# A change to a kernel

A Trainium2 kernel in raw Bass. Each change is traced through the code before it is run; then its result is given, and at the end why.

## The inputs

From the reference program:

~~~python
kernel_name = 'mk_metaformer_d2_conv_nchw128_r2_4f5443'
~~~

The reference program's inputs, by name, type and shape:

~~~text
x: float32 [16, 64, 36, 100]
L0_conv_w_d: float32 [64, 64, 1, 9]
L0_conv_w_u: float32 [64, 64, 1, 9]
L0_conv_w_r: float32 [64, 64, 9, 1]
L0_conv_w_l: float32 [64, 64, 9, 1]
L0_ffn_gate_w: float32 [32, 64]
L0_ffn_gate_b: float32 [32]
L0_ffn_weight1: float32 [32, 65, 256]
L0_ffn_weight2: float32 [32, 257, 64]
L1_conv_w_d: float32 [64, 64, 1, 9]
L1_conv_w_u: float32 [64, 64, 1, 9]
L1_conv_w_r: float32 [64, 64, 9, 1]
L1_conv_w_l: float32 [64, 64, 9, 1]
L1_ffn_W: float32 [64, 64]
L1_ffn_V: float32 [64, 64]
L1_ffn_gamma: float32 [64]
L1_ffn_beta: float32 [64]
~~~

## The kernel

This version passes the check below. Parts that the changes do not touch are left out, as marked.

~~~python
import concourse.bass as bass
from concourse import mybir
from contextlib import ExitStack
B, C, H, W = 16, 64, 36, 100
HB = B // 2
S = H * W
HP, WP = H // 2, W // 2
SLOT = S // 2
HALF = (HB + 1) * SLOT
KT = 9
OFFS = (0, -2, -1, 1, 2)
NO = len(OFFS)
CH_ROWS = 4
CH = CH_ROWS * W
NCH = H // CH_ROWS
RING = 3
E, D1, HID, D2, TOPK = 32, C + 1, 256, 257, 8
NG = 4
TC = 120
NTC = S // TC
EDGE = 2
SPLIT_TAPS = 2 * 2 * NO * 128
SPLIT_LINES = 4 * HB * (WP + 2 * EDGE)
SEG = 30
BODY = 4
EPS_C, EPS_T, EPS_BN = 1e-6, 1e-5, 1e-5
GONE = -3e38
def metaformer(nc, x, conv_w, gate_w, gate_b, weight1, weight2, rnn_w, rnn_v, gamma, beta, out, t_dram, x1_dram, x2_dram):
    fp32, fp32r = mybir.dt.float32, mybir.dt.float32r
    ALU = mybir.AluOpType
    ACT = mybir.ActivationFunctionType
    ds = bass.ds
    with ExitStack() as ctx:
        def sb(name, shape):
            return ctx.enter_context(nc.sbuf_tensor(name, shape, fp32))
        def sem(name):
            return ctx.enter_context(nc.semaphore(name))
        img = sb("img", [128, 2 * HALF])
        with nc.sbuf_tensor("split", [128, SPLIT_TAPS + SPLIT_LINES], fp32r) as split:
            pass
        xl = sb("xl", [128, 2 * S])
        ring = sb("ring", [128, RING * CH])
        sq = sb("sq", [128, 2 * CH])
        sums = sb("sums", [128, RING * CH])
        rparts = ctx.enter_context(nc.sbuf_tensor("rparts", [128, 2 * CH], fp32r))
        rstd = sb("rstd", [128, CH])
        pick = sb("pick", [128, 254])
        spread = ctx.enter_context(nc.sbuf_tensor("spread", [128, 5 * 128], fp32r))
        taps = sb("taps", [128, 4 * NO * 128])
        tt = sums[0:TC, 0:RING * 384]
        tt_pool = sq[:, 0:128]
        pooled_bns = sb("pooled_bns", [128, B * E])
        pooled = pooled_bns[0:D1, :]
        bns = pooled_bns[:, 0:NG * 2 * NCH * 6]
        ident = sb("ident", [128, 128])
        centre = sb("centre", [128, 128])
        average = sq[:, 0:128]
        gate_lhg = sb("gate_lhg", [128, 2 * 128])
        gate = gate_lhg[:, :]
# ... lines 60 to 73 left out
        PS = [ctx.enter_context(nc.psum_tensor(f"ps{i}", [128, 512], fp32)) for i in range(8)]
        def half(buf, h):
            return buf[h * 64:(h + 1) * 64]
        wraw = xl[:, 0:2 * C * KT]
        wt = xl[0:64, 2 * C * KT:2 * C * KT + 2 * KT * 128].rearrange("p (a k s o) -> p a k s o", a=2, k=KT, s=2)
        hidden = xl[:, S + 1024:S + 2048]
        outt = xl[0:64, S + 2048:S + 2560]
        yb = xl[0:65, 0:BODY * SEG * B].rearrange("p (s b t) -> p s b t", s=BODY, b=B)
        x2b = xl[0:64, 1920:3840].rearrange("p (b t) -> p b t", b=B)
        ob = xl[0:64, 3840:5760].rearrange("p (b t) -> p b t", b=B)
        wsc = [xl[:, 5760 + h * 64:5824 + h * 64] for h in range(2)]
        wrow = xl[0:64, 5888:5952]
        taps_part = [split[:, p * 2 * NO * 128:(p + 1) * 2 * NO * 128] for p in range(2)]
        def split_line(h, part):
            n = HB * (WP + 2 * EDGE)
            a = SPLIT_TAPS + (2 * h + part) * n
            return split[:, a:a + n].rearrange("p (b j) -> p b j", b=HB)
        def line_pairs(h, part, d=0):
            return split_line(h, part)[:, :, EDGE + d:EDGE + d + WP]
        slots = img[:, :].rearrange("p (z b t) -> p z b t", z=2, b=HB + 1)
        lh = slots[:, 0, 1, 0:2 * NG * 128]
        def w1_at(e):
            if e < 28:
                return slots[0:D1, 0, 1 + 2 * (e // 7), (e % 7) * HID:(e % 7 + 1) * HID]
            b, a = (3, e - 28) if e < 31 else (5, 0)
            return slots[0:D1, 1, b, 16 * C + a * HID:16 * C + (a + 1) * HID]
        def w2_at(c, e):
            return slots[:, 1, 1 + 2 * (2 * c + e // 16), (e % 16) * C:(e % 16 + 1) * C]
        def b2_at(e, n=1):
            if e % 16 < 12:
                b, a = (7, 1)[e // 16], 16 * C + (e % 16) * C
            else:
                b, a = 5, 16 * C + HID + (e // 16) * 4 * C + (e % 16 - 12) * C
            return slots[0:1, 1, b, a:a + n * C]
        setup_dma, consts, gate_t, gate_ready = sem("setup_dma"), sem("consts"), sem("gate_t"), sem("gate_ready")
        centre_ready, pick_ready, spread_ready = sem("centre_ready"), sem("pick_ready"), sem("spread_ready")
        wdma, wtr, wcp, taps_ready = ([sem(f"{n}{l}") for l in range(2)] for n in ("wdma", "wtr", "wcp", "taps_ready"))
        class Norm:
            def __init__(self, n):
# ... lines 113 to 117 left out
                if n in (1, 3):
                    self.copied = sem(f"ln{n}_copied")
                    self.taken = sem(f"ln{n}_taken")
                self.centred = sem(f"ln{n}_centred")
                self.squared = sem(f"ln{n}_squared")
                self.var = sem(f"ln{n}_var")
                self.kept = sem(f"ln{n}_kept")
                self.std = sem(f"ln{n}_std")
                self.inverse = sem(f"ln{n}_inverse")
# ... lines 127 to 152 left out
        SPREAD = (PS[4], PS[7])
        STEPS = [H - 1, H - 2, W - 1, W - 2]
        LINES0 = [1, H, 2 * H - 1, 2 * H + W - 2]
        STEPS0 = [0, H - 1, 2 * H - 3, 2 * H + W - 4]
        LINES = 2 * H + 2 * W - 4
        assert LINES == LINES0[3] + STEPS[3]
        def nat(t):
            v = t if len(t.shape) == 3 else t.rearrange("b c h w -> b c (h w)")
            return v.rearrange("(h b) c t -> h c b t", h=2)
        def nat_all(t):
            return t.rearrange("b c t -> c b t")
        def rows_view(p, h):
            return img[p[0]:p[1], h * HALF:(h + 1) * HALF].rearrange("p (b r j) -> p b r j", r=H, j=WP)
        def cols_view(p, h):
            return img[p[0]:p[1], h * HALF:(h + 1) * HALF].rearrange("p (b r j) -> p b r j", r=W, j=HP)
        LOW, HIGH, ALL = (0, 64), (64, 128), (0, 128)
        SIDE = (LOW, HIGH)
        def shape_of(k):
            rows = k < 2
            view, n, pairs = (rows_view, H, WP) if rows else (cols_view, W, HP)
            if k % 2 == 0:
                return view, int(rows), (lambda s: s), (lambda s: s + 1), pairs
            return view, int(rows), (lambda s: s * -1 + (n - 1)), (lambda s: s * -1 + (n - 2)), pairs
        def each_step(eng, k, step):
            n, first = STEPS[k], sum(STEPS[:k])
            with eng.Fori(0, n // 2) as j:
                for u in range(2):
                    step(j * 2 + u, [PS[2 * ((first + u) % 2) + h] for h in range(2)])
            if n % 2:
                step(n - 1, [PS[2 * (first % 2) + h] for h in range(2)])
        SRC = [nat(x), nat(x), nat(t_dram), nat(x1_dram)]
        DST = [None, nat(t_dram), nat(x1_dram), nat(x2_dram)]
        EPS = [EPS_C, EPS_T, EPS_C, EPS_T]
        N2 = 2 * NCH
        def index(u, k):
            g, d, v = u
            return g * N2 + (d * N2 + v * NCH + k)
        def ring_use(u, k):
            g, d, v = u
            return g * (N2 // RING) + (d * N2 + v * NCH + k) // RING
        def units_before(u):
            g, d, v = u
            return g * 2 + (2 * d + v)
        def batch(i, u):
            g, d, v = u
            return g * 2 + (2 * d + v) if i != 2 else g * -2 + (HB - 1 - 2 * d - v)
        SCALE = NCH + 4
        def behind(n, lag, units):
            k, j = n - lag, 0
            while k < 0:
                k, j = k + NCH, j + 1
            return units[j], k, (units + (None,))[j + 1]
        def pipeline(eng, i, phase, ending=None):
            if i == 1:
# ... lines 207 to 221 left out
        def stat_rows(v, k):
            return 2 * v + k % 2, 2 * (k // 2)
        def token_pieces(k):
            a, b = k * CH, (k + 1) * CH
            if b <= SLOT:
                return [(0, 0, a, CH)]
            if a >= SLOT:
                return [(0, 1, a - SLOT, CH)]
            return [(0, 0, a, SLOT - a), (SLOT - a, 1, 0, b - SLOT)]
        def slot_tokens(z, b, a, m):
            return slots[:, z, ds(b, 1), a:a + m].rearrange("p b t -> p (b t)")
        def whole(b):
            return slots[:, :, ds(b, 1), :].rearrange("p z b t -> p z (b t)")
        spare = slots[:, :, HB, :]
        def own(eng):
            eng.sem_inc(passed, 1)
        NIT = S // (BODY * SEG)
        HIT = NIT // 2
        block = ctx.enter_context(nc.Block())
        def sp_norm(sp, i, meanwhile=None):
            st = ln[i]
            def turn(g, final=False):
# ... lines 244 to 246 left out
                def chunk(t, n):
                    v, k = n // NCH, n % NCH
                    return t[:, :, ds(at[v], 1), k * CH:(k + 1) * CH].rearrange("h c b t -> h c (b t)")
                for n in range(N2):
                    r = n % RING
                    if DST[i] is None:
                        sp.wait_ge(st.centred, g * N2 + (n + 1))
                        own(sp)
                    else:
# ... lines 256 to 270 left out
        def load_w1(sp, e0, n):
            slot = slots[0:D1, 0, 1 + 2 * (e0 // 7), 0:n * HID] if e0 < 28 else slots[0:D1, 1, 3 if n > 1 else 5, 16 * C:16 * C + n * HID]
            sp.dma_start(slot.rearrange("p (e h) -> p e h", e=n),
                         weight1[e0:e0 + n].rearrange("e d h -> d e h")).then_inc(ew_dma, 16)
        def load_b2(sp, e0, n):
            sp.dma_start(b2_at(e0, n).rearrange("p (e o) -> p e o", e=n),
                         weight2[e0:e0 + n, HID:D2, :].rearrange("e p o -> p e o")).then_inc(ew_dma, 16)
        def load_w2(sp, part):
            c, e0 = part // 2, 16 * (part % 2)
            sp.dma_start(slots[:, 1, 1 + 2 * part, 0:16 * C].rearrange("p (e o) -> p e o", e=16),
                         weight2[e0:e0 + 16, c * 128:(c + 1) * 128, :].rearrange("e p o -> p e o")).then_inc(ew_dma, 16)
# ... lines 282 to 294 left out
        def sp_taps(sp, l):
            for q in range(4):
                sp.dma_start(half(wraw, q % 2)[:, (q // 2) * C * KT:(q // 2 + 1) * C * KT],
                             conv_w[4 * l + q].rearrange("o i a b -> o (i a b)")).then_inc(wdma[l], 16)
        @block.sync
        def _(sp):
            sp.dma_start(graw[:, :], gate_w).then_inc(setup_dma, 16)
            for q in range(4):
                sp.dma_start(gbias[q * E:(q + 1) * E, :], gate_b.rearrange("(e a) -> e a", a=1)).then_inc(setup_dma, 16)
            sp_taps(sp, 0)
            sp.dma_start(wraw_r[:, 0:64], rnn_w).then_inc(rdma, 16)
            sp.dma_start(wraw_r[:, 64:128], rnn_v).then_inc(rdma, 16)
            sp.dma_start(gb[:, 0:1], gamma.rearrange("(e a) -> e a", a=1)).then_inc(rdma, 16)
            sp.dma_start(gb[:, 1:2], beta.rearrange("(e a) -> e a", a=1)).then_inc(rdma, 16)
            sp_norm(sp, 0)
            sp_norm(sp, 1, meanwhile=lambda: early_weights(sp))
            sp.wait_ge(pool_read, NG)
            sp_taps(sp, 1)
            sp_norm(sp, 2)
            sp_norm(sp, 3)
            sp.wait_ge(rnn_ready, 1)
            with sp.Fori(0, NIT) as i:
                sp.dma_start(x2b, nat_all(x2_dram)[:, :, ds(i * (BODY * SEG), BODY * SEG)]).then_inc(x2_in, 16)
                sp.wait_ge(added, i * BODY + 2 * BODY)
                sp.dma_start(nat_all(out.rearrange("b c h w -> b c (h w)"))[:, :, ds(i * (BODY * SEG), BODY * SEG)],
                             ob).then_inc(out_st, 16)
            sp.wait_ge(out_st, 16 * (NIT + 1))
        @block.gpsimd
        def _(pool):
            done = [0]
            def alone(ins):
                done[0] += 1
                ins.then_inc(pool_done, 1)
                pool.wait_ge(pool_done, done[0])
            for buf, value in ((ident, 0.0), (average, 0.0), (fold, 0.0), (gate, 0.0), (wbd, 0.0), (taps, 0.0), (ones, 1.0),
                               (pooled, 1.0)):
                alone(pool.memset(buf[:, :], value))
            for n, value in enumerate(EPS + [EPS_BN]):
                alone(pool.memset(eps[:, n:n + 1], value))
            for h in range(2):
                alone(pool.memset(half(average, h)[:, h * 64:(h + 1) * 64], 1.0 / C))
            for base in (0, 64, -64):
                alone(pool.affine_select(out=fold[:, :], in_=fold[:, :], compare_op=ALU.not_equal, fill=0.5, base=base,
                                         pattern=[[-1, 128]], channel_multiplier=1))
            pool.affine_select(out=ident[:, :], in_=ident[:, :], compare_op=ALU.not_equal, fill=1.0, base=0,
                               pattern=[[-1, 128]], channel_multiplier=1).then_inc(consts, 1)
            alone(pool.memset(pick[:, :], 0.0))
            for h in range(2):
                alone(pool.memset(half(pick, h)[:, 126 + h:127 + h], 1.0 / C))
            ones_at = sums[:, 0:5 * 128]
            alone(pool.memset(ones_at, 0.0))
            pool.sem_inc(pick_ready, 1)
            for v in range(2):
                for k in range(NCH):
                    for h in range(2):
                        q, p = stat_rows(v, k)
                        part = ones_at[:, p * 64 + h * 64:p * 64 + (h + 1) * 64]
                        alone(pool.affine_select(out=part, in_=part, compare_op=ALU.not_equal, fill=1.0, base=-(32 * q + p + h),
                                                 pattern=[[0, 64]], channel_multiplier=1))
            pool.tensor_copy(spread[:, :], ones_at).then_inc(spread_ready, 1)
            with pool.Fori(0, NG) as g:
                pool.wait_ge(prob_ready, g * 2 + 2)
                own(pool)
                pool.tensor_copy(whole(2 * g), spare).then_inc(prob_saved, 1)
            pool.wait_ge(eo_mm, 1)
            pool.memset(lh, 0.0).then_inc(lh_zero, 1)
            pool.wait_ge(lh_ready, 1)
            pool.tensor_copy(lhg[:, :], lh[:, (NG - 1) * 256:NG * 256]).then_inc(lhg_ready, 1)
            with pool.Fori(0, NG - 1) as g:
                pool.wait_ge(ln[2].summed, g * N2 + N2)
                own(pool)
                pool.tensor_copy(lhg[:, :], lh[:, ds(g * -256 + (NG - 2) * 256, 256)]).then_inc(lhg_ready, 1)
        def pe_taps(pe, l):
            pe.wait_ge(wdma[l], 64)
            wk = wraw.rearrange("p (a i k) -> p a k i", a=2, k=KT)
            for a in range(2):
                for k in range(KT):
                    if a == 1 and k % 4 == 0:
                        pe.wait_ge(wcp[l], k // 4 + 1)
                    last = pe.transpose(PS[4 + k // 4][0:64, (k % 4) * 128:(k % 4 + 1) * 128], wk[:, a, k, :], ident[:, :])
                    if k % 4 == 3 or k == KT - 1:
                        last.then_inc(wtr[l], 1)
        def pe_norm(pe, i, before=None, after=None, ending=None):
            st = ln[i]
            source = sums if DST[i] is not None else ring
            def phase(units):
                for n in range(NCH):
                    u, k, prev = behind(n, 0, units)
                    if u:
                        r = k % RING
                        if before:
                            for m in ((0, 1) if k == 0 else (k + 1,)):
                                if m < NCH:
                                    before(u, m)
                        if i == 0:
                            pe.wait_ge(st.loaded[r], (ring_use(u, k) + 1) * 16)
                        else:
                            pe.wait_ge(st.summed, index(u, k + 1))
                        if k >= RING or prev:
                            pe.wait_ge(st.kept, index(u, k - RING + 1))
                        pe.matmul(PS[r][:, 0:CH], centre[:, :], source[:, r * CH:(r + 1) * CH], start=True, stop=True
                                  ).then_inc(st.centred, 1)
                    u, k, prev = behind(n, SCALE, units)
                    if u:
                        q, p = stat_rows(u[2], k)
                        if k == 0:
                            pe.wait_ge(st.rstd, units_before(u) + 1)
                        if k >= 2 or prev:
                            pe.wait_ge(st.normed, index(u, k - 1))
                        for part in range(2):
                            last = pe.matmul(SPREAD[(u[2] * NCH + k) % 2][:, 0:CH], spread[32 * q:32 * q + 32, p * 64:p * 64 + 128],
                                             rparts[32 * q:32 * q + 32, part * CH:(part + 1) * CH],
                                             start=(part == 0), stop=(part == 1))
                        last.then_inc(st.spread, 1)
                    u, k, prev = behind(n, 3, units)
                    if u:
                        q, p = stat_rows(u[2], k)
                        c0 = 126 - 32 * (q % 2) - p
                        j = (u[2] * NCH + k) % 2
                        pe.wait_ge(st.squared, index(u, k + 1))
                        pe.matmul(PS[3][u[2] * 64:(u[2] + 1) * 64, 0:CH], pick[:, c0:c0 + 64], sq[:, j * CH:(j + 1) * CH],
                                  start=(k == 0), stop=(k == NCH - 1)).then_inc(st.var, 1)
                    u, k, prev = behind(n, SCALE + 2, units)
                    if u and after:
                        after(u, k, prev)
            pipeline(pe, i, phase, ending)
        def pe_rows(pe, l, k):
            def step(s, banks):
                for h in range(2):
                    acc = banks[h][:, 0:HB * WP].rearrange("p (b j) -> p b j", b=HB)
                    def products(tap_part, line_part):
                        for d in OFFS:
                            t0 = (k * NO + d + 2) * 128
                            ins = pe.matmul(acc, taps_part[tap_part][:, t0:t0 + 128], line_pairs(h, line_part, d),
                                            start=(tap_part == line_part == 0 and d == OFFS[0]),
                                            stop=(line_part == 1 and d == OFFS[-1]))
                        return ins
                    pe.wait_ge(hi[l][h], s + LINES0[k])
                    products(0, 0)
                    products(1, 0)
                    pe.wait_ge(lo[l][h], s + LINES0[k])
                    products(0, 1).then_inc(conv[l][h], 1)
            each_step(pe, k, step)
        def pe_columns(pe, l, k):
            view, s0, src, _, pairs = shape_of(k)
            with pe.Fori(0, STEPS[k]) as s:
                at = pe.snap(src(s))
                for h in range(2):
                    acc = PS[h][:, 0:HB * pairs].rearrange("p (b j) -> p b j", b=HB)
                    v = view(ALL, h)
                    pe.wait_ge(state[l][h], s + LINES0[k])
                    for n, d in enumerate(OFFS):
                        lo, hi = max(0, -d), min(pairs, pairs - d)
                        last = pe.matmul(acc[:, :, lo:hi], taps[:, (k * NO + d + 2) * 128:(k * NO + d + 3) * 128],
                                         v[:, s0:s0 + HB, ds(at, 1), lo + d:hi + d].rearrange("p b r j -> p b (r j)"),
                                         start=(n == 0), stop=(n == NO - 1))
                    last.then_inc(conv[l][h], 1)
        def pe_layer(pe, l):
            pe.wait_ge(taps_lo[l], 1)
            pe_rows(pe, l, 0)
            pe_rows(pe, l, 1)
            pe_columns(pe, l, 2)
            pe_columns(pe, l, 3)
        def logits(pe, u, k, prev):
            g, _, v = u
            if v == 0:
                return
            if k >= 2:
                pe.wait_ge(ln[1].taken, g * NCH + (k - 1))
            pe.wait_ge(ln[1].normed, index(u, k + 1))
            for v in range(2):
                last = pe.matmul(PS[5 + k % 2][:, 0:CH], gate[:, v * 128:(v + 1) * 128],
                                 xl[:, v * S + k * CH:v * S + (k + 1) * CH], start=(v == 0), stop=(v == 1))
            last.then_inc(ln[1].mixed, 1)
        def pooling(pe, g):
            for c in range(NTC + 2):
                if c in (0, NTC // 2):
                    pe.wait_ge(prob_ready, g * 2 + (c // (NTC // 2) + 1))
                    own(pe)
                if c < NTC:
                    bank = PS[5 + c % RING]
                    if c >= RING:
                        pe.wait_ge(tt_ready[(c - RING) % 2], g * (NTC // 2) + ((c - RING) // 2 + 1))
                    pe.transpose(bank[0:TC, 0:128], slots[:, c // (NTC // 2), HB, (c % (NTC // 2)) * TC:(c % (NTC // 2) + 1) * TC], ident[:, :])
                    for v in range(2):
                        last = pe.transpose(bank[0:TC, 128 + v * 128:256 + v * 128],
                                            xl[:, v * S + c * TC:v * S + (c + 1) * TC], ident[:, :])
                    last.then_inc(transposed, 1)
                if c >= 2:
                    m = c - 2
                    pe.wait_ge(tt_ready[m % 2], g * (NTC // 2) + (m // 2 + 1))
                    o = (m % RING) * 384
                    for v in range(2):
                        last = pe.matmul(PS[0][v * 64:(v + 1) * 64, 0:128], tt[:, o + v * 64:o + (v + 1) * 64],
                                         tt[:, o + 128 + v * 128:o + 256 + v * 128], start=(m == 0), stop=(m == NTC - 1))
                    last.then_inc(pool_mm, 1)
            pe.wait_ge(pool_kept, g + 1)
            own(pe)
            pe.transpose(PS[1][:, 0:128], tt_pool, ident[:, :]).then_inc(pool_tr, 1)
            pe.wait_ge(pool_read, g + 1)
        def mixture(pe, u, k):
            g, d, v = u
            n = v * NCH + k
            if n == 0:
                pe.wait_ge(lhg_ready, g + (d + 1))
            if n >= 2:
                pe.wait_ge(ln[2].summed, index(u, k - 1))
            for o, z, a, m in token_pieces(k):
                last = pe.matmul(PS[5 + n % 2][:, o:o + m], lhg[:, (1 - v) * 128:(2 - v) * 128],
                                 slot_tokens(z, g * -2 + (HB - 2 - 2 * d), a, m), start=True, stop=True)
            last.then_inc(ln[2].mixed, 1)
        def rnn_input(pe, u, k, prev):
            n = u[2] * NCH + k
            if k >= 2 or prev:
                pe.wait_ge(ln[3].taken, index(u, k - 1))
            pe.wait_ge(ln[3].normed, index(u, k + 1))
            for o, z, a, m in token_pieces(k):
                last = pe.matmul(PS[5 + n % 2][:, o:o + m], wbd[:, :], slot_tokens(z, batch(3, u), a, m), start=True, stop=True)
            last.then_inc(ln[3].mixed, 1)
        def fill_input(pe, bank, h, z, t0, s, c0, w, first):
            acc = PS[bank][0:64, 0:SEG * B].rearrange("p (t b) -> p b t", b=B)
            images = img[:, :].rearrange("p (z n) -> p z n", z=2)[:, ds(z, 1), s * SEG:s * SEG + HB * SLOT]
            tok = images.rearrange("p z (b t) -> p (z b) t", b=HB)[:, :, ds(t0 + c0, w)]
            pe.matmul(acc[:, h * HB:(h + 1) * HB, c0:c0 + w], wsc[h], tok, start=first, stop=True, skip_group_check=True)
        @block.tensor
        def _(pe):
# ... lines 521 to 543 left out
                if e % 16 == 15:
                    last.then_inc(hid_mm, 1)
            pe_taps(pe, 1)
            eo = PS[2][0:64, :].rearrange("p (b e) -> p e b", e=E)
            for e in range(E):
                if e % 16 == 0:
                    pe.wait_ge(hid_act, e // 16 + 1)
                for c in range(2):
                    pe.matmul(eo[:, e, :], w2_at(c, e), hidden[:, e * 32 + c * 16:e * 32 + (c + 1) * 16],
                              start=(c == 0), stop=False)
                last = pe.matmul(eo[:, e, :], b2_at(e), ones[:, 0:B], start=False, stop=True)
            last.then_inc(eo_mm, 1)
            pe.wait_ge(outt_ready, 1)
            for g in range(NG):
                last = pe.transpose(PS[3][:, g * 64:(g + 1) * 64], outt[:, g * 128:(g + 1) * 128], ident[0:64, 0:64])
            last.then_inc(lh_tr, 1)
            pe.wait_ge(wcp[1], 6)
            pe_norm(pe, 2, before=lambda u, k: mixture(pe, u, k))
            pe_layer(pe, 1)
            pe.wait_ge(rnn_w_ready, 1)
            pe_norm(pe, 3, after=lambda *at: rnn_input(pe, *at))
            pe.wait_ge(bn_dve, 1)
            pe.matmul(PS[7][:, 0:1], fold[:, :], bnm[:, 0:1], start=True, stop=True).then_inc(bn_pe, 1)
            pe.wait_ge(bn_dve, 2)
            pe.matmul(PS[7][:, 2:3], fold[:, :], bnm[:, 3:4], start=True, stop=True).then_inc(bn_pe, 1)
            pe.wait_ge(bn_dve, 3)
            pe.transpose(PS[7][0:64, 64:128], wrow, ident[0:64, 0:64])
            pe.transpose(PS[7][0:1, 128:192], bnm[0:64, 8:9], ident[0:64, 0:64]).then_inc(bn_pe, 1)
            pe.wait_ge(rnn_ready, 1)
            with pe.Fori(0, 2) as z:
                for h in range(2):
                    fill_input(pe, 0, h, z, 0, 0, 0, SEG, h == 0)
                with pe.Fori(0, HIT) as j:
                    t0 = j * (BODY * SEG)
                    for s in range(BODY):
                        for t in range(SEG):
                            n = s * SEG + t
                            if n == 0:
                                pe.wait_ge(step_y, BODY * SEG)
                                pe.sem_clear(step_y)
                            else:
                                pe.wait_ge(step_y, n)
                            if t == 0:
                                pe.sem_inc(seg_done, 1)
                            prev = yb[:, s, :, t - 1] if t else yb[:, (s - 1) % BODY, :, SEG - 1]
                            for c in range(2):
                                last = pe.matmul(PS[s % 2][c * 32:(c + 1) * 32, t * B:(t + 1) * B], vt[:, c * 32:(c + 1) * 32],
                                                 prev, start=False, stop=True, skip_group_check=True)
                            last.then_inc(step_mm, 1)
                            if t < 20:
                                fill_input(pe, (s + 1) % 2, t // 10, z, t0, s + 1, (t % 10) * 3, 3, t == 0)
            pe.wait_ge(step_y, BODY * SEG)
            pe.sem_inc(seg_done, 1)
        def split_taps(act, l):
            act.wait_ge(taps_ready[l], 1)
            act.wait_ge(ln[2 * l].normed, NG * N2)
            act.activation(taps_part[0], taps[:, 0:2 * NO * 128], ACT.Copy).then_inc(taps_hi[l], 1)
        def act_relayout(act, l):
            relayout(act, l, 1, lambda o, a: act.activation(o, a, ACT.Copy))
        def relayout(eng, l, h, move):
            eng.wait_ge(state[l][h], LINES0[2] - 1)
            eng.wait_ge(lo[l][h], LINES0[2] - 1)
            eng.sem_inc(relaid[l][h], 1)
            with eng.Fori(0, HB) as b:
                eng.wait_ge(relaid[l][h], b + 1)
                own(eng)
                for hp in range(2):
                    for wp in range(2):
                        dst = cols_view(SIDE[hp], h)[:, ds(b, 1), wp::2, :].rearrange("p b w j -> p (b w) j")
                        src = rows_view(SIDE[wp], h)[:, ds(b + 1, 1), hp::2, :].rearrange("p b r j -> p j (b r)")
                        last = move(dst, src)
                last.then_inc(relaid[l][h], 1)
            eng.wait_ge(relaid[l][h], HB + 1)
            eng.sem_inc(state[l][h], 1)
        def act_norm(act, i, copy=False, ending=None):
            st = ln[i]
            def natural(u, k):
                r = k % RING
                if k >= RING or u[1] or u[2]:
                    act.wait_ge(st.stored[r], ring_use(u, k) * 16)
                    own(act)
                for h in range(2):
                    for hp in range(2):
                        dst = half(sums, h)[:, r * CH:(r + 1) * CH].rearrange("p (r w) -> p r w", w=W)[:, hp::2, :]
                        src = cols_view(SIDE[hp], h)[:, ds(batch(i, u), 1), :, k * (CH_ROWS // 2):(k + 1) * (CH_ROWS // 2)]
                        last = act.activation(dst, src.rearrange("p b w j -> p j (b w)"), ACT.Copy)
                last.then_inc(st.copied, 1)
            def phase(units):
                for n in range(NCH):
                    u, k, prev = behind(n, 0, units)
                    if u and copy:
                        natural(u, k)
                    u, k, prev = behind(n, 2, units)
                    if u:
                        j = (u[2] * NCH + k) % 2
                        act.wait_ge(st.kept, index(u, k + 1))
                        if k >= 2 or prev:
                            act.wait_ge(st.var, index(u, k - 1))
                        act.activation(sq[:, j * CH:(j + 1) * CH], xl[:, u[2] * S + k * CH:u[2] * S + (k + 1) * CH], ACT.Square
                                       ).then_inc(st.squared, 1)
                    u, k, prev = behind(n, 3, units)
                    if u and k == NCH - 1:
                        act.wait_ge(st.var, index(u, NCH))
                        act.activation(half(rstd, u[2]), half(PS[3], u[2])[:, 0:CH], ACT.Sqrt, bias=half(eps, u[2])[:, i:i + 1]
                                       ).then_inc(st.std, 1)
            pipeline(act, i, phase, ending)
        def take_logits(act, g, k):
            act.wait_ge(ln[1].mixed, g * NCH + (k + 1))
            for o, z, a, m in token_pieces(k):
                last = act.activation(spare[:, z, a:a + m], PS[5 + k % 2][:, o:o + m], ACT.Identity, bias=gbias[:, 0:1])
            last.then_inc(ln[1].taken, 1)
        def route(act, g):
            for k in range(NCH):
                take_logits(act, g, k)
            act.activation(warm[:, :], ones[0:1, 0:1], ACT.Exp)
            act.wait_ge(top_found, g + 1)
            own(act)
            act.activation(whole(2 * g), spare, ACT.Exp, bias=stat[:, 0:1], accum_out=stat[:, 1:2]).then_inc(exp_done, 1)
            sums_stored(act, g)
            for c in range(1, NTC, 2):
                take_transposed(act, g, c, lambda o, a: act.activation(o, a, ACT.Copy))
            act.wait_ge(pool_mm, g * NTC + NTC)
            act.activation(tt_pool, PS[0][:, 0:128], ACT.Copy).then_inc(pool_kept, 1)
            act.wait_ge(pool_tr, g + 1)
            for v in range(2):
                for h in range(2):
                    last = act.activation(pooled[0:C, ds(g * 128 + (2 * v + h) * E, E)],
                                          half(PS[1], h)[:, v * 64 + h * E:v * 64 + (h + 1) * E], ACT.Copy)
            last.then_inc(pool_read, 1)
            act.wait_ge(prob_saved, g + 1)
            own(act)
        def sums_stored(eng, g):
            for r in range(RING):
                eng.wait_ge(ln[1].stored[r], g * (16 * N2 // RING) + 16 * N2 // RING)
            own(eng)
        def take_transposed(eng, g, c, move):
            eng.wait_ge(transposed, g * NTC + (c + 1))
            if c >= RING:
                eng.wait_ge(pool_mm, g * NTC + (c - RING + 1))
            move(tt[:, (c % RING) * 384:(c % RING + 1) * 384], PS[5 + c % RING][0:TC, 0:384]).then_inc(tt_ready[c % 2], 1)
        @block.scalar
        def _(act):
            act.wait_ge(setup_dma, 80)
            act.wait_ge(consts, 1)
            act_norm(act, 0)
            split_taps(act, 0)
            act_relayout(act, 0)
            for h in range(2):
                act.wait_ge(state[0][h], LINES)
            act_norm(act, 1, copy=True, ending=lambda g: route(act, g))
            for j in range(2):
                act.wait_ge(hid_mm, j + 1)
                act.activation(hidden[:, j * 512:(j + 1) * 512], PS[j][:, :], ACT.Gelu).then_inc(hid_act, 1)
            act_norm(act, 2)
            split_taps(act, 1)
            act_relayout(act, 1)
            for h in range(2):
                act.wait_ge(state[1][h], LINES)
            for r in range(RING):
                act.wait_ge(ln[2].stored[r], 16 * NG * (N2 // RING))
            act_norm(act, 3, copy=True)
            act.wait_ge(bn_pe, 2)
            act.activation(bnm[0:64, 4:5], PS[7][0:64, 2:3], ACT.Sqrt, bias=eps[0:64, 4:5]).then_inc(bn_std, 1)
            act.wait_ge(rnn_ready, 1)
            act.activation(warm[:, :], ones[0:1, 0:1], ACT.Sigmoid)
            with act.Fori(0, NIT) as i:
                for s in range(BODY):
                    act.wait_ge(added, i * BODY + (s + 1))
                    for t in range(SEG):
                        n = s * SEG + t
                        act.wait_ge(step_mm, n + 1)
                        if n == BODY * SEG - 1:
                            act.sem_clear(step_mm)
                        act.activation(yb[0:64, s, :, t], PS[s % 2][0:64, t * B:(t + 1) * B], ACT.Sigmoid).then_inc(step_y, 1)
        def dve_taps(dve, l):
            for a in range(2):
                for j, (k0, k1) in enumerate(((0, 4), (4, 8), (8, 9))):
                    dve.wait_ge(wtr[l], a * 3 + j + 1)
                    dve.tensor_copy(wt[:, a, k0:k1, :, :],
                                    PS[4 + j][0:64, 0:(k1 - k0) * 128].rearrange("p (k s o) -> p k s o", s=2, o=64)
                                    ).then_inc(wcp[l], 1)
            dve.wait_ge(wcp[l], 6)
            for q in range(4):
                for ip in range(2):
                    for op in range(2):
                        d0, d1 = (-2, 2) if ip == op else (-1, 2) if ip < op else (-2, 1)
                        k0 = 2 * d0 + 4 + ip - op
                        dst = half(taps, ip)[:, q * NO * 128:(q + 1) * NO * 128].rearrange("p (d o c) -> p d o c", d=NO, o=2)
                        last = dve.tensor_copy(dst[:, d0 + 2:d1 + 3, op, :], wt[:, q // 2, k0:k0 + 2 * (d1 - d0) + 1:2, q % 2, :])
            last.then_inc(taps_ready[l], 1)
            dve.wait_ge(taps_ready[l], 1)
        def dve_norm(dve, i, later=None, ending=None):
            st = ln[i]
            def total(u, k):
                r = k % RING
                dve.wait_ge(st.loaded[r], (ring_use(u, k) + 1) * 16)
                if i == 2:
                    if k >= RING or u[1] or u[2]:
                        dve.wait_ge(st.stored[r], ring_use(u, k) * 16)
                    dve.wait_ge(st.mixed, index(u, k + 1))
                    add = PS[5 + (u[2] * NCH + k) % 2][:, 0:CH]
                else:
                    dve.wait_ge(st.copied, index(u, k + 1))
                    add = sums[:, r * CH:(r + 1) * CH]
                dve.tensor_tensor(sums[:, r * CH:(r + 1) * CH], add, ring[:, r * CH:(r + 1) * CH], ALU.add).then_inc(st.summed, 1)
            def keep(u, k):
                c0 = u[2] * S + k * CH
                dve.wait_ge(st.centred, index(u, k + 1))
                dve.tensor_copy(xl[:, c0:c0 + CH], PS[k % RING][:, 0:CH]).then_inc(st.kept, 1)
            def scale(u, k, at):
                c0 = u[2] * S + k * CH
                xc, rs = xl[:, c0:c0 + CH], SPREAD[(u[2] * NCH + k) % 2][:, 0:CH]
                dve.wait_ge(st.spread, index(u, k + 1))
                if i in (0, 2):
                    for h in range(2):
                        for wp in range(2):
                            dst = rows_view(SIDE[wp], h)[:, ds(at, 1), k * CH_ROWS:(k + 1) * CH_ROWS, :]
                            parity = (lambda t: half(t, h).rearrange("p (r j e) -> p r j e", j=WP, e=2)[:, :, :, wp])
                            last = dve.tensor_tensor(dst.rearrange("p b r j -> p (b r) j"), parity(xc), parity(rs), ALU.mult)
                elif i == 1:
                    last = dve.tensor_tensor(xc, xc, rs, ALU.mult)
                else:
                    for o, z, a, c in token_pieces(k):
                        last = dve.tensor_tensor(slot_tokens(z, batch(i, u), a, c), xc[:, o:o + c], rs[:, o:o + c], ALU.mult)
                last.then_inc(st.normed, 1)
            def phase(units):
                at = {}
                for u in units[1:]:
                    if u and i in (0, 2):
                        at[u[1:]] = batch(i, u) + 1 if isinstance(u[0], int) else dve.snap(batch(i, u) + 1)
                for n in range(NCH):
                    u, k, _ = behind(n, 0, units)
                    if u and i > 0:
                        total(u, k)
                    u, k, _ = behind(n, 1, units)
                    if u:
                        keep(u, k)
                    u, k, _ = behind(n, SCALE + 1, units)
                    if u:
                        scale(u, k, at.get(u[1:]))
                    u, k, _ = behind(n, SCALE + 3, units)
                    if u and later:
                        later(u, k)
                    u, k, _ = behind(n, 4, units)
                    if u and k == NCH - 1:
                        r0, high, low = half(rstd, u[2]), half(rparts, u[2])[:, 0:CH], half(rparts, u[2])[:, CH:2 * CH]
                        dve.wait_ge(st.std, units_before(u) + 1)
                        dve.reciprocal(r0, r0).then_inc(st.inverse, 1)
                        dve.wait_ge(st.inverse, units_before(u) + 1)
                        own(dve)
                        dve.tensor_copy(high, r0).then_inc(st.high, 1)
                        dve.wait_ge(st.high, units_before(u) + 1)
                        own(dve)
                        dve.tensor_tensor(low, r0, high, ALU.subtract).then_inc(st.rstd, 1)
            pipeline(dve, i, phase, ending)
        def dve_route(dve, g):
            dve.wait_ge(ln[1].taken, g * NCH + NCH)
            own(dve)
            dve.max(top8[:, :], spare).then_inc(top_max, 1)
            dve.wait_ge(top_max, g + 1)
            dve.tensor_scalar(stat[:, 0:1], top8[:, 0:1], -1.0, None, ALU.mult).then_inc(top_found, 1)
            other = slots[:, :, 1, :]
            dve.match_replace(other, top8[:, :], spare, GONE).then_inc(replaced, 1)
            dve.wait_ge(exp_done, g + 1)
            own(dve)
            dve.reciprocal(stat[:, 2:3], stat[:, 1:2]).then_inc(inverse, 1)
            dve.wait_ge(replaced, g + 1)
            own(dve)
            def keep_top(z):
                dve.scalar_tensor_tensor(out=spare[:, z], in0=other[:, z], scalar=GONE / 2, in1=whole(2 * g)[:, z],
                                         op0=ALU.is_lt, op1=ALU.mult).then_inc(kept_top, 1)
            def scale(z):
                dve.wait_ge(kept_top, g * 2 + (z + 1))
                if z == 0:
                    dve.wait_ge(inverse, g + 1)
                own(dve)
                dve.tensor_scalar(spare[:, z], spare[:, z], stat[:, 2:3], None, ALU.mult).then_inc(prob_ready, 1)
            keep_top(0)
            scale(0)
            sums_stored(dve, g)
            for c in range(0, NTC, 2):
                take_transposed(dve, g, c, lambda o, a: dve.tensor_copy(o, a))
                if c == 0:
                    keep_top(1)
                if c == 2:
                    scale(1)
        def split_low(dve, l, h, line, after):
            dve.wait_ge(hi[l][h], after)
            dve.wait_ge(state[l][h], after)
            own(dve)
            dve.tensor_tensor(line_pairs(h, 1), line, line_pairs(h, 0), ALU.subtract).then_inc(lo[l][h], 1)
        def dve_rows(dve, l, k):
            target = shape_of(k)[3]
            def step(s, banks):
                at = target(s) if isinstance(s, int) else dve.snap(target(s))
                for h in range(2):
                    acc = banks[h][:, 0:HB * WP].rearrange("p (b j) -> p b j", b=HB)
                    line = rows_view(ALL, h)[:, 1:1 + HB, ds(at, 1), :].rearrange("p b r j -> p b (r j)")
                    dve.wait_ge(conv[l][h], s + (STEPS0[k] + 1))
                    own(dve)
                    dve.scalar_tensor_tensor(out=line_pairs(h, 0), in0=acc, scalar=0.0, in1=line, op0=ALU.max, op1=ALU.add
                                             ).then_inc(hi[l][h], 1)
                    dve.scalar_tensor_tensor(out=line, in0=acc, scalar=0.0, in1=line, op0=ALU.max, op1=ALU.add
                                             ).then_inc(state[l][h], 1)
                    split_low(dve, l, h, line, s + (LINES0[k] + 1))
            each_step(dve, k, step)
        def dve_columns(dve, l, k):
            view, s0, _, target, pairs = shape_of(k)
            with dve.Fori(0, STEPS[k]) as s:
                at = dve.snap(target(s))
                for h in range(2):
                    acc = PS[h][:, 0:HB * pairs].rearrange("p (b j) -> p b j", b=HB)
                    line = view(ALL, h)[:, s0:s0 + HB, ds(at, 1), :].rearrange("p b r j -> p b (r j)")
                    dve.wait_ge(conv[l][h], s + (STEPS0[k] + 1))
                    dve.scalar_tensor_tensor(out=line, in0=acc, scalar=0.0, in1=line, op0=ALU.max, op1=ALU.add
                                             ).then_inc(state[l][h], 1)
        def dve_layer(dve, l):
            dve.wait_ge(ln[2 * l].normed, NG * N2)
            for h in range(2):
                dve.sem_inc(state[l][h], 1)
            for h in range(2):
                for part in range(2):
                    for at in (0, EDGE + WP):
                        dve.tensor_copy(split_line(h, part)[:, :, at:at + EDGE],
                                        pick[:, 0:HB * EDGE].rearrange("p (b j) -> p b j", b=HB))
                line = rows_view(ALL, h)[:, 1:1 + HB, 0, :]
                dve.tensor_copy(line_pairs(h, 0), line).then_inc(hi[l][h], 1)
                split_low(dve, l, h, line, 1)
            dve.wait_ge(taps_hi[l], 1)
# ... lines 873 to 878 left out
        def bn_take(dve, u, k):
            g, d, v = u
            dve.wait_ge(ln[3].mixed, index(u, k + 1))
            dve.bn_stats(bns[:, ds(g * (N2 * 6) + (d * N2 + v * NCH + k) * 6, 6)], PS[5 + (v * NCH + k) % 2][:, 0:CH]
                         ).then_inc(ln[3].taken, 1)
        @block.vector
        def _(dve):
# ... lines 886 to 888 left out
            for v in range(2):
                for h in range(2):
                    c0 = v * 128 + v * 64 + h * E
                    last = dve.tensor_copy(half(gate, h)[:, c0:c0 + E], PS[7][0:C, 0:E])
            last.then_inc(gate_ready, 1)
            dve.wait_ge(rnn_t, 1)
# ... lines 895 to 906 left out
            for g in range(NG):
                for v in range(2):
                    for h in range(2):
                        p, c0 = v * 64 + h * E, (2 * g + v) * 128 + h * 64
                        last = dve.tensor_copy(lh[p:p + E, c0:c0 + 64], PS[3][p:p + E, g * 64:(g + 1) * 64])
            last.then_inc(lh_ready, 1)
            dve_norm(dve, 2)
            dve_layer(dve, 1)
            dve_norm(dve, 3, later=lambda u, k: bn_take(dve, u, k))
            def link(ins, n):
                ins.then_inc(bn_step, 1)
                dve.wait_ge(bn_step, n)
# ... lines 919 to 947 left out
_INS = ['x', 'L0_conv_w_d', 'L0_conv_w_u', 'L0_conv_w_r', 'L0_conv_w_l', 'L0_ffn_gate_w', 'L0_ffn_gate_b', 'L0_ffn_weight1',
        'L0_ffn_weight2', 'L1_conv_w_d', 'L1_conv_w_u', 'L1_conv_w_r', 'L1_conv_w_l', 'L1_ffn_W', 'L1_ffn_V', 'L1_ffn_gamma',
        'L1_ffn_beta']
_OUTS = [((B, C, H, W), 'float32')]
def kernel(**inputs):
# ... lines 953 to 958 left out
    for name in _INS:
        v = _np.ascontiguousarray(inputs[name])
        arrays[f"in_{name}_dram"] = v
        a[name] = nc.dram_tensor(f"in_{name}_dram", v.shape, _mybir.dt.from_np(v.dtype), kind="ExternalInput").ap()
    outs = [nc.dram_tensor(f"out_{i}_dram", shape, _mybir.dt.from_np(_np.dtype(dtype)), kind="ExternalOutput").ap()
            for i, (shape, dtype) in enumerate(_OUTS)]
    scratch = [nc.dram_tensor(f"{n}_dram", (B, C, S), _mybir.dt.float32, kind="Internal").ap() for n in ("t", "x1", "x2")]
# ... lines 966 to 971 left out
~~~

## The check

Each version is built for the chip and then run in the instruction-level simulator with its race detector on. The run must end, and the outputs must be finite and agree with the reference within bounds. A version can fail by a data race, a semaphore race, a deadlock, NaN or inf, wrong values, a read of memory that it has not written, or a refusal by the build. The simulator fills memory that was never written with NaN and refuses most reads of bytes that still belong to an earlier tile. The race detector takes semaphore waits and drains, with what follows from them, as order. Queue order serves between TensorE's matmuls and transposes, except in the row-tile case below; on another engine it does not order a compute instruction's write after an earlier compute instruction's read, whatever the distance. It also counts as data races, when nothing orders them, two engines on one PSUM bank and 32-partition quadrant, reads included; two matmuls from different row tiles of one tiling mode into one bank and quadrant; and two Pool instructions in which different Q7 cores both read or both write the same 16 partitions, the cores being counted from each operand's start partition. A wait on an engine's compute instruction covers its earlier compute instructions. Most reads of SBUF or PSUM bytes last written under another tensor's name are refused, padding included.

## Change 1, to the kernel above

~~~diff
--- before.py
+++ after.py
@@ -406,7 +406,7 @@
                                              rparts[32 * q:32 * q + 32, part * CH:(part + 1) * CH],
                                              start=(part == 0), stop=(part == 1))
                         last.then_inc(st.spread, 1)
-                    u, k, prev = behind(n, 3, units)
+                    u, k, prev = behind(n, 2, units)
                     if u:
                         q, p = stat_rows(u[2], k)
                         c0 = 126 - 32 * (q % 2) - p
@@ -633,14 +633,15 @@
                     u, k, prev = behind(n, 0, units)
                     if u and copy:
                         natural(u, k)
-                    u, k, prev = behind(n, 2, units)
+                    u, k, prev = behind(n, 1, units)
                     if u:
                         j = (u[2] * NCH + k) % 2
-                        act.wait_ge(st.kept, index(u, k + 1))
+                        act.wait_ge(st.centred, index(u, k + 1))
                         if k >= 2 or prev:
                             act.wait_ge(st.var, index(u, k - 1))
-                        act.activation(sq[:, j * CH:(j + 1) * CH], xl[:, u[2] * S + k * CH:u[2] * S + (k + 1) * CH], ACT.Square
-                                       ).then_inc(st.squared, 1)
+                        act.activation(sq[:, j * CH:(j + 1) * CH], PS[k % RING][:, 0:CH], ACT.Square).then_inc(st.squared, 1)
+                        act.activation(xl[:, u[2] * S + k * CH:u[2] * S + (k + 1) * CH], PS[k % RING][:, 0:CH], ACT.Copy
+                                       ).then_inc(st.kept, 1)
                     u, k, prev = behind(n, 3, units)
                     if u and k == NCH - 1:
                         act.wait_ge(st.var, index(u, NCH))
@@ -685,6 +686,7 @@
         def _(act):
             act.wait_ge(setup_dma, 80)
             act.wait_ge(consts, 1)
+            act.wait_ge(taps_ready[0], 1)
             act_norm(act, 0)
             split_taps(act, 0)
             act_relayout(act, 0)
@@ -694,6 +696,7 @@
             for j in range(2):
                 act.wait_ge(hid_mm, j + 1)
                 act.activation(hidden[:, j * 512:(j + 1) * 512], PS[j][:, :], ACT.Gelu).then_inc(hid_act, 1)
+            act.wait_ge(taps_ready[1], 1)
             act_norm(act, 2)
             split_taps(act, 1)
             act_relayout(act, 1)
@@ -746,10 +749,6 @@
                     dve.wait_ge(st.copied, index(u, k + 1))
                     add = sums[:, r * CH:(r + 1) * CH]
                 dve.tensor_tensor(sums[:, r * CH:(r + 1) * CH], add, ring[:, r * CH:(r + 1) * CH], ALU.add).then_inc(st.summed, 1)
-            def keep(u, k):
-                c0 = u[2] * S + k * CH
-                dve.wait_ge(st.centred, index(u, k + 1))
-                dve.tensor_copy(xl[:, c0:c0 + CH], PS[k % RING][:, 0:CH]).then_inc(st.kept, 1)
             def scale(u, k, at):
                 c0 = u[2] * S + k * CH
                 xc, rs = xl[:, c0:c0 + CH], SPREAD[(u[2] * NCH + k) % 2][:, 0:CH]
@@ -775,9 +774,6 @@
                     u, k, _ = behind(n, 0, units)
                     if u and i > 0:
                         total(u, k)
-                    u, k, _ = behind(n, 1, units)
-                    if u:
-                        keep(u, k)
                     u, k, _ = behind(n, SCALE + 1, units)
                     if u:
                         scale(u, k, at.get(u[1:]))
~~~

### Trace

1. The diff, hunk by hunk.
 - PE: `var` matmul moves from lag 3 to lag 2 (`sq`, `pick`, PS[3], `squared`, `var`).
 - ACT: Square moves to lag 1, waits `centred`, and reads PS[k % 3] instead of `xl`. A new Copy moves PS[k % 3] to `xl` and increments `kept`.
 - ACT waits `taps_ready[0]` before norm 0.
 - ACT waits `taps_ready[1]` before norm 2.
 - DVE: `keep` is deleted, with its wait on `centred` and its increment of `kept`.
 - DVE: the lag 1 call of `keep` is deleted.

2. Legality and values. PS[r][:, 0:400] is fp32, 1600 of 2048 bytes in one bank. ACT may read PSUM and write SBUF. Copy leaves fp32 as it is, and Square sees the same numbers as before. `sq` and `xl` chunks are both 400 wide.

3. Can PE overwrite PS[r] while ACT reads it? Centre matmul k waits `kept` at `index(u, k - RING + 1)`, that is chunk k-3. Chunk 3 waits for 1: Copy of chunk 0, which follows Square of chunk 0 on ACT, and a wait on an instruction covers its earlier ones. Chunk 0 of a following unit waits for the previous chunk 6; 9 is a multiple of 3, so the bank is the same. No DVE access to PS[0..2] remains in the norm. After the norm, `pe_rows` waits `hi`. DVE produces it after its `std` waits, and ACT's Sqrt follows all the copies.

4. Does the `sq` pair hold? Square k waits `var` at k-1, so chunk k-2 has been read. For k of 0 or 1 with no previous unit, ACT has already waited `var` for all nine chunks before Sqrt, or waited `pool_tr` for `tt_pool`. At the start of norm 0, `average` shares `sq`. Its use in making `centre` must precede a correct centre matmul, and ACT now waits on that matmul directly; the setup lines themselves are left out.

5. Could the lags deadlock? Count steps continuously across units.
 - ACT step n does natural n, then Square n-1, waiting on `centred` n-1 (PE step n-1) and `var` n-3 (PE step n-1).
 - PE step n does centre n, waiting on `kept` n-3 (ACT step n-2), and `var` n-2, waiting on `squared` n-2 (ACT step n-1).
 - With copy, centre n also needs DVE total n, which needs natural n, at the head of ACT step n.
 - Last chunk: `var` 8 is PE step 10, Sqrt ACT step 11, `rstd` DVE step 12, first spread PE step 13.
 Every edge points to an earlier step or to an earlier place in the same one, so no cycle appears. Lags 1 and 2 drain sooner than the existing lag 15.

6. RAW on `xl`: does DVE `scale` see ACT's Copy, with no wait on `kept` left? DVE waits `std` at lag 4, k = 8. Sqrt is at ACT step 11, the last Copy at step 9, so that wait covers all nine copies. `scale` starts at step 14. It is ordered.

7. WAR on `xl`: unit u reuses the half of the unit two before, whose `scale` now reads on another engine. ACT's link is `centred`.
 - k = 0: PE's preceding step has waited on `normed` well past the older unit's chunk 0.
 - k = 4: PE step 3 has issued spread chunk 8 of the older unit after waiting on `normed` for its chunk 6. Chunk 4 is covered.
 - k = 5: step 4 begins the next unit's spread with `index(u, -1)`, covering the older chunk 7.
 - k = 8: step 5 waits `index(u, 0)`, covering the older chunk 8, and centre 8 comes later.
 The PE queue carries these waits ahead of the centre matmul, so `centred` implies them. In norm 1, PE's logits and pooling reads of `xl` also precede the next g's centre matmul, and matmuls complete in program order as the Trainium skill's TensorE page ("TensorE: Matmul & The Clock Gate") states.

8. Which other orders did `keep`'s wait on `centred` give? `total` rewrites `sums[r]`, which PE read for chunk k-3.
 - Norm 2: `total` waits `mixed` k. `before(u, k + 1)` issues mixture k at PE step k-1, after centre k-2. For k = 3, mixture 3 follows centre 1, so centre 0 is covered. For k = 0 and 1, mixture runs at step 0 after the whole previous unit's centring.
 - Norms 1 and 3: `natural` k follows Square k-2, which waited `centred` k-2; for k = 0 it waited on the previous chunk 7, and chunk 6 was needed. `total` waits `copied`.
 The replacement links are present.

9. Does ACT's write of `rstd` still follow DVE's reads, now that the `kept` link is gone? Sqrt waits `var` 9, PE step 10. At PE step 4 PE waited for the previous unit's `rstd`, which is later than the same half's use two units before. Ordered.

10. Aliases under `xl`. `wraw` and `wt` occupy columns 0 to 3455. In norms 0 and 2, PE reads `wraw` and DVE reads `wt` until `taps_ready[l]`; the two added waits close both. `dve_taps` needs only `wtr`, from PE, so ACT's wait closes no visible cycle. For l = 1 ACT has already issued both Gelus, so `hid_act` is out. `hidden` and `outt` are read by PE before norm 2's centre matmuls.

11. `split` was freed just before `xl`, so it shares leading bytes with it. Before norms 1 and 3, ACT waits `state` LINES on both halves, which covers DVE's row work on `split`. PE's row matmuls precede its centre matmuls, hence `centred`. Norms 0 and 2's last `xl` reads are closed by `split_taps` waiting `normed` at NG * N2. Copy rewrites each chunk under the name `xl` before `scale` reads it.

12. PS[3]: Sqrt reads one half's quadrants while PE's `var` for the next unit writes the other half. The same half is reused only after the previous unit's `rstd` wait. The var matmul contracts all 128 partitions, so row tiles do not differ. Parts of `sp_norm`, `turn`, `pipeline`, `dve_layer` and the DVE setup are left out; the verdict rests on the printed lines.

13. Weighing. No printed line yields a fault. The riskiest new access is ACT's Copy into `xl` against DVE's `scale` two units back. It is closed by PE's `pe.wait_ge(st.normed, index(u, k - 1))` ahead of the centre matmul that ACT waits on. The next riskiest, `sums` in norm 2, is closed by the `mixed` wait. The forecast is a pass, with a race in unseen setup as the remaining risk.

Verdict before the run: it passes the check (chance of passing: 86 in 100).

### Result

The version passed the check.

## Why change 1 passed

A near version failed with a data race:

~~~text
RaceCondition: Single-core race (core 0)
WRITE(xl) without proper synchronization with prior op READ(xl) which is DVE instruction #18, but this WRITE is only synchronized with DVE instructions through #14.
Prior Instruction I-7524 : DVE TensorCopy out=[dt.float32@taps_set+163904:[[2560, 64], [128, 5], [1, 64]]] in=[dt.float32@xl_set+1152:[[7200, 64], [256, 5], [1, 64]]] 
Current Instruction I-4937 : ACT Activation out=[dt.float32@xl_set+800:[[7200, 128], [1, 400]]] in=[dt.float32@ps2_set:[[512, 128], [1, 400]], 0, 1, 0] func=ActivationFunctionType.Copy  update:S[ln0_kept]++1
~~~

From that version to this one:

~~~diff
--- before.py
+++ after.py
@@ -687,4 +687,5 @@
             act.wait_ge(setup_dma, 80)
             act.wait_ge(consts, 1)
+            act.wait_ge(taps_ready[0], 1)
             act_norm(act, 0)
             split_taps(act, 0)
@@ -696,4 +697,5 @@
                 act.wait_ge(hid_mm, j + 1)
                 act.activation(hidden[:, j * 512:(j + 1) * 512], PS[j][:, :], ACT.Gelu).then_inc(hid_act, 1)
+            act.wait_ge(taps_ready[1], 1)
             act_norm(act, 2)
             split_taps(act, 1)
~~~

The easiest break was `xl` before norm 0. `wt` is a view of `xl[0:64]`, columns 1152 to 3455, which `dve_taps` reads to build `taps`. In the base kernel `keep` wrote `xl` on DVE, behind the closing `dve.wait_ge(taps_ready[l], 1)` of `dve_taps`. The change moves that write to ACT, whose `st.centred` wait proves PE progress but not those DVE reads.

The near version lacks only the two added ACT waits. Its message pairs I-7524, a DVE TensorCopy reading `xl` from column 1152 into `taps`, with I-4937, the ACT Copy of chunk 2 writing columns 800 to 1199, so 1152 to 1199 overlap. ACT was ordered only through DVE #14, and the read is #18. `act.wait_ge(taps_ready[0], 1)` ahead of `act_norm(act, 0)` closes it: `last.then_inc(taps_ready[l], 1)` sits on the last tap copy, and a wait on an engine's compute instruction covers its earlier compute instructions.

The deciding rule comes from the check's text and the message: a write needs an ordering path from every earlier read on another engine. The Trainium skill likewise says engines are ordered only through semaphores. Before norm 2 PE's centre matmul waits `summed`, which DVE increments after `dve_taps`, so there ACT's `centred` wait already covers those DVE reads; no run of a version missing only the `taps_ready[1]` wait is shown.

On a chip. No chip run of this version is shown, and a pass in the simulator leaves that open.

The trace in hindsight. The forecast was right. Step 10 decided it: both alias pairs named, both waits matched. Columns "0 to 3455" recount correctly (1152 + 2304 = 3456).

Step 12 is false in "only after the previous unit's `rstd` wait". Counting from the reusing unit's start, its first `var` is PE step 2, while PE waits for the previous unit's `rstd` at step 4. The wait that protects the half is for the unit two before, at step 13 - 18 = -5; its conclusion stands.

Step 4's `centre` setup and the unit sequence behind steps 5 and 7 rested on left-out lines. The pass settles those doubts for the simulator.

To carry over. When a PSUM evacuation moves to another engine, list what the old engine's waits protected in the destination buffer, earlier reads through aliased views included, and find a semaphore wait on the new engine for each.
